# A change to a kernel

A Trainium2 kernel in raw Bass. Each change is traced through the code before it is run; then its result is given, and at the end why.

## The inputs

From the reference program:

~~~python
kernel_name = 'mk_vit_tower_d1_tok_img1024_r4_246456'
~~~

The reference program's inputs, by name, type and shape:

~~~text
x: float32 [64, 96, 96, 3]
L0_tok_W_proj: float32 [256, 768]
L0_tok_b_proj: float32 [256]
L0_tok_pos_emb: float32 [36, 256]
L0_attn_Wq: float32 [256, 1024]
L0_attn_Wk: float32 [256, 1024]
L0_attn_Wv: float32 [256, 1024]
L0_attn_Wb: float32 [256, 8]
L0_attn_Wa: float32 [256, 8]
L0_attn_Wo: float32 [1024, 256]
L0_attn_ln1_w: float32 [256]
L0_attn_ln1_b: float32 [256]
L0_attn_ln2_w: float32 [256]
L0_attn_ln2_b: float32 [256]
L0_attn_W1: float32 [256, 1024]
L0_attn_b1: float32 [1024]
L0_attn_W2: float32 [1024, 256]
L0_attn_b2: float32 [256]
L0_ffn_norm_w: float32 [256]
L0_ffn_router_w: float32 [256, 8]
L0_ffn_w1: float32 [8, 256, 512]
L0_ffn_w3: float32 [8, 256, 512]
L0_ffn_w2: float32 [8, 512, 256]
~~~

## The kernel

This version passes the check below. Parts that the changes do not touch are left out, as marked.

~~~python
from contextlib import ExitStack
import concourse.bass as bass
from concourse import mybir
ALU = mybir.AluOpType
ACT = mybir.ActivationFunctionType
F32 = mybir.dt.float32
F16 = mybir.dt.float16
U32 = mybir.dt.uint32
U16 = mybir.dt.uint16
AX_X = mybir.AxisListType.X
IMAGES = 64
SEQ = 36
D = 256
# ... lines 14 to 16 left out
E, FE = 8, 512
UNIT_IMAGES = 8
UNITS = IMAGES // UNIT_IMAGES
# ... lines 20 to 23 left out
KD = D // 128
# ... lines 25 to 29 left out
LOOPS = 2
L2_EPS = 1e-6
WS = 64.0
OS = 16.0
WCOLS = KD * H * DK
WALL = 6 * WCOLS
# ... lines 36 to 43 stand in the diff
        r_hi r_lo r_loaded0 r_loaded1""".split(),
# ... lines 45 to 58 stand in the diff
    def turn(self, base):
        self.base, self.n = base, 0
    def link(self, ins):
        self.n += 1
        ins.then_inc(self.sem, 1)
# ... lines 64 to 72 left out
def route_constants(nc, pool, m, made):
    nc.gpsimd.memset(m.earlier[:], 1.0).then_inc(made, 1)
    nc.gpsimd.memset(m.all_ones[:], 1.0).then_inc(made, 1)
    nc.gpsimd.memset(m.not_first[:], 1.0).then_inc(made, 1)
    nc.gpsimd.memset(m.ones_row[:], 1.0).then_inc(made, 1)
    exact = dict(allow_small_or_imprecise_dtypes=True)
    nc.gpsimd.iota(m.expert_no[:], [[1, E]], base=0, channel_multiplier=0, **exact).then_inc(made, 1)
    nc.gpsimd.iota(m.by128[:], [[128, IMAGES * SEQ // 128]], base=0, channel_multiplier=0, **exact).then_inc(made, 1)
    nc.gpsimd.iota(m.tile_no[:], [[1, SLOT_TILES]], base=0, channel_multiplier=0, **exact).then_inc(made, 1)
    nc.gpsimd.iota(m.row_no[:], [[1, 128]], base=0, channel_multiplier=0, **exact).then_inc(made, 1)
    nc.gpsimd.iota(m.name_of[:], [[1, 2], [2 * TT, TILES]], base=FIRST_CODE, channel_multiplier=2, **exact).then_inc(made, 1)
    nc.gpsimd.iota(m.spare_row[:], [[128, SLOT_TILES]], base=2 * IMAGES * SEQ, channel_multiplier=1, **exact).then_inc(made, 1)
    pool.wait_ge(made, 10 + ONE)
    nc.gpsimd.affine_select(out=m.earlier[:], in_=m.earlier[:], compare_op=ALU.is_gt, fill=0.0, base=0,
                            pattern=[[1, TT]], channel_multiplier=-1).then_inc(made, 1)
    nc.gpsimd.affine_select(out=m.not_first[:], in_=m.not_first[:], compare_op=ALU.is_gt, fill=0.0, base=0,
                            pattern=[[0, E], [1, TILES]], channel_multiplier=0).then_inc(made, 1)
    pool.wait_ge(made, 12 + ONE)
def phase_tokens(nc, m):
    with ExitStack() as own:
        def sb(name, shape, dt):
            return own.enter_context(nc.sbuf_tensor("t_" + name, shape, dt))
        (x_loaded0, x_loaded1, x_hi, x_lo, tok_ready, tok_taken, var_ready, root_ready, n_ready, nt_ready, nt_scaled, nt_hi, nt_lo,
         order, w_hi, w_lo, *w_loaded) = m.sems["tokens"]
        p_loaded, p_hi, p_lo, s_loaded, s_hi, pos_loaded, consts, made, x0_lo = m.sems["weights"]
        x_loaded = [x_loaded0, x_loaded1]
# ... lines 99 to 112 left out
        def _(sp):
            def bring_x(u):
# ... lines 115 to 120 left out
                sp.dma_start(xin[u % 2][:], m.x[u]).then_inc(x_loaded[u % 2], 16)
            def bring_w(u):
                if u >= 2:
                    sp.wait_ge(w_lo, u - 1)
                sp.dma_start(piece[u % 2][:], m.wqk_in[u]).then_inc(w_loaded[u % 2], 16)
# ... lines 126 to 128 left out
            for dst, src in m.plain[:2]:
                sp.dma_start(dst, src).then_inc(pos_loaded, 16)
            for src, _, _, stage in small:
                sp.dma_start(stage[:], src).then_inc(s_loaded, 16)
            for dst, src in m.plain[2:]:
                sp.dma_start(dst, src).then_inc(consts, 16)
            bring_w(0)
            bring_w(1)
            for phase in ("grams", "mix", "moe"):
                for name, s in zip(SEMAPHORES[phase], m.sems[phase]):
# ... lines 139 to 145 left out
        def _(act):
            def split_x(u):
                act.wait_ge(x_loaded[u % 2], 16 * (u // 2 + 1))
                if u >= 2:
                    act.wait_ge(tok_ready, u - 1)
                nc.scalar.activation(xh[u % 2][:], xin[u % 2][:], ACT.Copy).then_inc(x_hi, 1)
            def weights(u):
                act.wait_ge(w_loaded[u % 2], 16 * (u // 2 + 1))
                nc.scalar.activation(m.wall_hi[:, u * RP:(u + 1) * RP], piece[u % 2][:], ACT.Copy, scale=WS).then_inc(w_hi, 1)
            def split_nt(u):
# ... lines 156 to 160 left out
                for k in range(KD):
                    last = nc.scalar.activation(nts[u % 2][:, k, :], nt_ps[u % 2][:, k, :], ACT.Identity,
                                                scale=m.ln1[:, 0, k:k + 1], bias=m.ln1[:, 1, k:k + 1])
                last.then_inc(nt_scaled, 1)
                act.wait_ge(nt_scaled, u + 1)
                nc.scalar.activation(m.nt_hi[:, u, :, :], nts[u % 2][:], ACT.Copy).then_inc(nt_hi, 1)
            act.wait_ge(p_loaded, 16)
            nc.scalar.activation(m.wp_hi[:], p_stage[:], ACT.Copy, scale=WS).then_inc(p_hi, 1)
# ... lines 169 to 171 left out
            for _, hi, _, stage in small:
                nc.scalar.activation(hi[:], stage[:], ACT.Copy, scale=WS).then_inc(s_hi, 1)
# ... lines 174 to 183 left out
        def _(pool):
# ... lines 185 to 197 left out
            for p in range(2):
                nc.gpsimd.memset(m.qk_hi[p][:], 0.0).then_inc(made, 1)
                nc.gpsimd.memset(m.qk_lo[p][:], 0.0).then_inc(made, 1)
            pool.wait_ge(made, 9)
            lower(1, 0)
            lower(1, 1)
            for u in range(UNITS):
                if u + 2 < UNITS:
                    lower(u + 2, 0)
                pool.wait_ge(var_ready, u + 1)
                nc.gpsimd.tensor_tensor(m.rstd[0:TT, TPU:2 * TPU], m.vareps[0:TT, TPU:2 * TPU], m.minus_half[0:TT, 0:TPU],
                                        ALU.pow).then_inc(root_ready, 1)
# ... lines 210 to 212 left out
                nc.gpsimd.tensor_tensor(m.first_root[0:TT, u, :], m.vareps[0:TT, 0:TPU], m.minus_half[0:TT, 0:TPU], ALU.pow).then_inc(root_ready, 1)
            for g in range(3):
                nc.gpsimd.memset(m.wbd[g][:], 0.0).then_inc(made, 1)
            pool.wait_ge(made, 12)
        @block.tensor
        def _(pe):
# ... lines 219 to 237 left out
            def turn_over(u):
                p = u % 2
                if u == 0:
                    pe.wait_ge(made, 5)
# ... lines 242 to 256 left out
        def _(dve):
            chain = Chain(dve, order)
            chain.turn(0)
            def norms(u):
# ... lines 261 to 263 left out
                nc.vector.scalar_tensor_tensor(m.h[:, u, :], tok_ps[p], 1.0 / WS, m.pos[:], ALU.mult, ALU.add).then_inc(tok_taken, 1)
# ... lines 265 to 275 left out
                if u >= 1:
                    dve.wait_ge(root_ready, 2 * u)
                var = m.first_mv[:, u, :, 1]
                nc.vector.tensor_scalar(m.vareps[:, 0:TPU], var, EPS, None, ALU.add)
                nc.vector.tensor_scalar(m.vareps[:, TPU:2 * TPU], var, 1.0 + EPS, EPS * EPS, ALU.mult, ALU.add).then_inc(var_ready, 1)
# ... lines 281 to 284 left out
                dve.wait_ge(root_ready, 2 * u + 1)
# ... lines 286 to 291 left out
            def split_nt(u):
                dve.wait_ge(nt_hi, u + 1)
                nc.vector.tensor_tensor(m.nt_lo[:, u, :, :], nts[u % 2][:], m.nt_hi[:, u, :, :], ALU.subtract).then_inc(nt_lo, 1)
            def weights(u):
                dve.wait_ge(w_hi, u + 1)
                nc.vector.scalar_tensor_tensor(m.wall_lo[:, u * RP:(u + 1) * RP], piece[u % 2][:], WS, m.wall_hi[:, u * RP:(u + 1) * RP],
                                               ALU.mult, ALU.subtract).then_inc(w_lo, 1)
            dve.wait_ge(p_hi, 1)
            nc.vector.scalar_tensor_tensor(m.wp_lo[:], p_stage[:], WS, m.wp_hi[:], ALU.mult, ALU.subtract).then_inc(p_lo, 1)
            dve.wait_ge(x_hi, 1)
            for half in range(2):
                part = slice(None), slice(KX * half, KX * half + KX)
                nc.vector.tensor_tensor(xl[0][part], xin[0][part], xh[0][part], ALU.subtract).then_inc(x0_lo, 1)
# ... lines 305 to 307 left out
            for _, hi, lo, stage in small:
                nc.vector.scalar_tensor_tensor(lo[:], stage[:], WS, hi[:], ALU.mult, ALU.subtract)
            weights(0)
            for u in range(UNITS):
                norms(u)
            split_nt(UNITS - 1)
            dve.wait_ge(nt_lo, UNITS)
def phase_attend(nc, m):
# ... lines 316 to 322 stand in the diff
    with ExitStack() as own:
        def sb(name, shape, dt):
            return own.enter_context(nc.sbuf_tensor("g_" + name, shape, dt))
        qks = [sb(f"qks{p}", [128, 2, UT], F32) for p in range(2)]
# ... lines 327 to 332 left out
        gram = sb("gram", [128, SEQ, 2 * SEQ], F32)
# ... lines 334 to 338 left out
        square = [sb(f"square{i}", [128, SEQ, SEQ], F32) for i in range(3)]
        mask_alpha, mask_beta, decay = (lambda b: square[2 * b % 3]), (lambda b: square[(2 * b + 1) % 3]), (lambda b: square[(2 * b + 2) % 3])
        at, wt = mask_alpha, mask_beta
        prod = [sb(f"prod{i}", [128, SEQ * SEQ // 8 + SEQ], F32) for i in range(2)]
        w_out = sb("w_out", [128, SEQ, 2 * SEQ], F16)
        r_stage = [w_out[:].rearrange("p s n -> p (s n)").bitcast(F32)[:, p * RP:(p + 1) * RP] for p in range(2)]
# ... lines 345 to 353 left out
        ot_h, ot_l = sb("ot_h", [128, H, UT], F16), sb("ot_l", [128, H, UT], F16)
        nts = m.wp_hi[:].bitcast(F32)[:, 0:KD * UT].rearrange("p (k t) -> p k t", t=UT)
# ... lines 356 to 358 left out
        at_h, at_l = (g[:].rearrange("p a b c -> p (a b c)").bitcast(F16).rearrange("p (f t) -> p f t", t=UT) for g in gsb)
        ht_h, ht_l = (w[0][:, 0:KD * UT].rearrange("p (k t) -> p k t", t=UT) for w in (m.qk_hi, m.qk_lo))
        x2, n_tok = m.pos, m.bproj[:].rearrange("p (j d) -> p j d", d=D)
        out_ps, fed_ps = (m.ps[0:TT, b:b + 2, :].rearrange("p b n -> p (b n)")[:, 0:TPU * D] for b in (6, 4))
# ... lines 363 to 368 stand in the diff
        assert THIRD * 3 == SEQ
        first_root = lambda u: max(1, 2 * u)
        last_root = lambda u: min(2 * u + 3, 2 * UNITS)
        block = own.enter_context(nc.Block())
        @block.tensor
        def _(pe):
            def project(u, h):
# ... lines 376 to 378 left out
                for c, (whi, wlo) in enumerate([(m.wq_hi, m.wq_lo), (m.wk_hi, m.wk_lo)]):
                    terms = [t for k in range(KD) for t in passes(
# ... lines 381 to 429 left out
            def mix(u):
                pe.wait_ge(w_loaded, 128 * u + 128)
                pe.wait_ge(v_hi, ONE + u * VH + VH)
                pe.wait_ge(v_lo, ONE + u * VH + VH)
                for h in range(H):
                    if h < BANKS and u >= 2:
                        pe.wait_ge(a_act, ONE + (u - 2) * FC + FC - BANKS + (h + 2) % BANKS + 1)
# ... lines 437 to 466 left out
            def feed_up(u):
                pe.wait_ge(nt_hi, ONE + u + 1)
                pe.wait_ge(nt_lo, ONE + u + 1)
                for f in range(FC):
# ... lines 471 to 476 left out
                    else:
                        pe.wait_ge(a_act, ONE + u * FC + f - BANKS + 1)
# ... lines 479 to 483 left out
                    last.then_inc(a_ready, 1)
# ... lines 485 to 545 left out
        def _(act):
            def take(u, h):
                if h % 4 == 0 and u >= 1:
                    act.wait_ge(stored[h // 4], u * 128)
                act.wait_ge(gram_ready, ONE + u * H + h + 1)
                nc.scalar.activation(gsb[h // 4][:, h % 4, :, :].rearrange("p c n -> p (c n)"),
                                     m.ps[:, 4 + h % 2, 0:PAIRS * 72], ACT.Copy).then_inc(gram_taken, 1)
            def head(u, h):
# ... lines 554 to 557 left out
                nc.scalar.activation(qks[p][:], m.ps[:, 2 * p:2 * p + 2, 0:UT], ACT.Silu, scale=1.0 / WS).then_inc(qk_act, 1)
# ... lines 559 to 561 left out
                nc.scalar.activation(m.qk_hi[p][:, 0:2 * UT].rearrange("p (c t) -> p c t", c=2), qks[p][:], ACT.Copy).then_inc(qk_hi, 1)
# ... lines 563 to 565 left out
            def bring(i):
                if i >= 2:
                    act.wait_ge(r_lo, ONE + i - 1)
                act.dma_start(r_stage[i % 2], m.rest_in[i]).then_inc(r_loaded[i % 2], 16)
            def rest(i):
                act.wait_ge(r_loaded[i % 2], 16 * (i // 2 + 1))
                at_col = REST0 + i * RP
                nc.scalar.activation(m.wall_hi[:, at_col:at_col + RP], r_stage[i % 2], ACT.Copy, scale=WS).then_inc(r_hi, 1)
                if 1 <= i < REST_PIECES - 1:
                    bring(i + 1)
            def gates(u):
                if u >= 1:
                    act.wait_ge(small_stored, u * 16 * SMALL)
                act.wait_ge(logits_ready, ONE + u + 1)
                nc.scalar.activation(ba_sb[:], m.ps[0:2 * H, 6, 0:UT], ACT.Sigmoid, scale=1.0 / WS).then_inc(gates_taken, 1)
            def values(u, t0, t1):
                for t in range(t0, t1):
# ... lines 583 to 587 left out
                    nc.scalar.activation(vs[half][0:rows, :], m.ps[0:rows, t % BANKS, :], ACT.Silu, scale=1.0 / WS).then_inc(v_act, 1)
# ... lines 589 to 591 left out
                    nc.scalar.activation(v_h[g][0:rows, half * 512:half * 512 + 512], vs[half][0:rows, :], ACT.Copy).then_inc(v_hi, 1)
            def heads(u):
                act.wait_ge(wo_ready, ONE + u)
                for h in range(H):
                    act.wait_ge(o_ready, ONE + u * H + h + 1)
                    nc.scalar.activation(ot_h[:, h, :], m.ps[:, h % BANKS, 0:UT], ACT.Copy, scale=OS / QS).then_inc(o_hi, 1)
            def rows_over(u):
# ... lines 599 to 604 left out
                act.wait_ge(a_ready, ONE + u * FC)
                nc.scalar.activation(ht_h[:], nts, ACT.Copy).then_inc(nt_hi, 1)
            def feed(u):
                act.wait_ge(y_ready, ONE + u)
                for f in range(FC):
                    n = u * FC + f
                    act.wait_ge(a_ready, ONE + n + 1)
                    if n >= 2:
                        act.wait_ge(a_lo, ONE + n - 1)
                    nc.scalar.activation(a_s[f % 2][:], m.ps[:, inner_bank(f), 0:UT], ACT.Gelu, scale=1.0 / WS,
                                         bias=m.b1[:, f:f + 1]).then_inc(a_act, 1)
                    act.wait_ge(a_act, ONE + n + 1)
                    nc.scalar.activation(at_h[:, f, :], a_s[f % 2][:], ACT.Copy).then_inc(a_hi, 1)
            bring(0)
            bring(1)
            head(0, 0)
            head(0, 1)
            for u in range(UNITS):
# ... lines 623 to 633 left out
                if u >= 1:
                    act.wait_ge(small_stored, u * 16 * SMALL)
                nc.scalar.activation(qn_sb[:], sum_ps, ACT.Copy).then_inc(norms_taken, 1)
            values(0, 0, VH)
            heads(0)
# ... lines 639 to 645 stand in the diff
                    values(2, 0, VH // 2)
                rows_over(u)
                if u + 2 < UNITS:
                    values(u + 2, VH // 2 if u == 0 else 0, VH)
                feed(u)
        @block.gpsimd
        def _(pool):
            def prepare(b):
                pool.wait_ge(loaded, 64 * b + 64)
                pool.wait_ge(built, ONE + b)
                nc.gpsimd.tensor_tensor(pool_carry[:], m.minus_half[:, 0:1], m.minus_half[:, 0:1], ALU.mult)
# ... lines 657 to 664 left out
                nc.gpsimd.tensor_tensor(beta_k[:], gate[:, 0, :], rk[b % 2][:, 0, :], ALU.mult).then_inc(inv, 1)
                kk = gram[:, :, SEQ:2 * SEQ]
                nc.gpsimd.tensor_tensor(kk, kk, rk[b % 2][:, 0, :].unsqueeze(1).to_broadcast([128, SEQ, SEQ]), ALU.mult).then_inc(masks, 1)
# ... lines 668 to 676 left out
            def unit_root(nth):
                pool.wait_ge(var_ready, ONE + nth)
                nc.gpsimd.tensor_tensor(m.rstd[0:TT, 0:TPU], m.vareps[0:TT, 0:TPU], m.minus_half[0:TT, 0:TPU], ALU.pow).then_inc(root_ready, 1)
# ... lines 680 to 686 left out
            def values(u):
                for t in range(VH):
# ... lines 689 to 691 left out
                    nc.gpsimd.tensor_tensor(v_l[g][0:rows, half * 512:half * 512 + 512], vs[half][0:rows, :],
                                            v_h[g][0:rows, half * 512:half * 512 + 512], ALU.subtract).then_inc(v_lo, 1)
            route_constants(nc, pool, m, made)
            LATE = BATCHES - 1
            for b in range(LATE):
                prepare(b)
                begin(b)
                if b == 0:
                    pool.wait_ge(r_lo, ONE + REST_PIECES)
                    nc.gpsimd.memset(w_out[:], 0.0).then_inc(cleared, 1)
# ... lines 702 to 720 left out
        def _(dve):
# ... lines 722 to 724 left out
            def low(b, slot):
# ... lines 726 to 729 left out
                nc.vector.tensor_tensor(m.qk_lo[p][:, 0:2 * UT].rearrange("p (c t) -> p c t", c=2), qks[p][:],
                                        m.qk_hi[p][:, 0:2 * UT].rearrange("p (c t) -> p c t", c=2), ALU.subtract).then_inc(qk_lo, 1)
            def rest(i):
                dve.wait_ge(r_hi, ONE + i + 1)
                at_col = REST0 + i * RP
                nc.vector.scalar_tensor_tensor(m.wall_lo[:, at_col:at_col + RP], r_stage[i % 2], WS, m.wall_hi[:, at_col:at_col + RP],
                                               ALU.mult, ALU.subtract).then_inc(r_lo, 1)
# ... lines 737 to 739 left out
            def squares(b):
                dve.wait_ge(loaded, 64 * b + 64)
# ... lines 742 to 760 left out
            def column(b, s):
# ... lines 762 to 773 left out
                if s == 2:
                    dve.wait_ge(order, chain.base + chain.n)
# ... lines 776 to 819 left out
            def solve(b, k, us):
                while k < STEPS and us > 0:
                    us -= step(b, k)
                    k += 1
                return (b, k) if k < STEPS else (b + 1, 0)
            def heads(u):
                for h in range(H):
                    dve.wait_ge(o_hi, ONE + u * H + h + 1)
                    nc.vector.scalar_tensor_tensor(ot_l[:, h, :], m.ps[:, h % BANKS, 0:UT], OS / QS, ot_h[:, h, :],
                                                   ALU.mult, ALU.subtract).then_inc(o_lo, 1)
            def spreads(rows):
# ... lines 831 to 838 left out
                nc.vector.tensor_scalar(m.vareps[:, 0:TPU], m.mv[:, :, 1], EPS, None, ALU.add).then_inc(var_ready, 1)
            def residual(u):
# ... lines 841 to 843 left out
                nc.vector.scalar_tensor_tensor(x2[:], out_ps, 1.0 / (WS * OS), m.n1[:, u, :], ALU.mult, ALU.add).then_inc(x2_taken, 1)
                dve.wait_ge(x2_taken, ONE + u + 1)
                spreads(lambda j: x2[:, j * D:(j + 1) * D])
            def second_norm(u):
                dve.wait_ge(root_ready, ONE + first_root(u))
# ... lines 849 to 853 left out
            def rows_over(u):
                dve.wait_ge(nt_hi, ONE + u + 1)
                nc.vector.tensor_tensor(ht_l[:], nts, ht_h[:], ALU.subtract).then_inc(nt_lo, 1)
            def feed(u):
                for f in range(FC):
                    dve.wait_ge(a_hi, ONE + u * FC + f + 1)
                    nc.vector.tensor_tensor(at_l[:, f, :], a_s[f % 2][:], at_h[:, f, :], ALU.subtract).then_inc(a_lo, 1)
            def rows_done(u):
                dve.wait_ge(h_ready, ONE + 2 * u + 2)
                dve.wait_ge(y_ready, ONE + u + 1)
                nc.vector.scalar_tensor_tensor(m.h[:, u, :], fed_ps, 1.0 / WS, m.h[:, u, :], ALU.mult, ALU.add).then_inc(y_taken, 1)
                dve.wait_ge(y_taken, ONE + u + 1)
                spreads(lambda j: m.h[:, u, j * D:(j + 1) * D])
            def last_norm(u):
                dve.wait_ge(root_ready, ONE + last_root(u))
                for j in range(TPU):
                    nc.vector.scalar_tensor_tensor(m.n1[:, u, j * D:(j + 1) * D], m.h[:, u, j * D:(j + 1) * D], m.mv[:, j, 0:1],
                                                   m.rstd[:, j:j + 1].to_broadcast([TT, D]), ALU.subtract, ALU.mult)
            chain.turn(ONE)
            at_b, at_k = 0, 0
            for b in range(BATCHES):
                for slot in range(SLOTS):
# ... lines 876 to 878 left out
                        rest(REST_SLOTS[n])
                    if N_SLOT <= n < N_SLOT + TILES:
                        plain_norm((n - N_SLOT) // TPU, (n - N_SLOT) % TPU)
                    if b >= 1 and slot == LOADED:
# ... lines 883 to 888 stand in the diff
            heads(0)
            squares(LATE)
# ... lines 891 to 900 stand in the diff
                    rows_over(u)
                if u >= 1:
                    rows_done(u - 1)
                if u + 2 < UNITS:
# ... lines 905 to 907 left out
                if late or u == 0:
                    at_b, at_k = solve(at_b, at_k, 4.5)
                feed(u)
                if u == 0:
# ... lines 912 to 918 stand in the diff
            assert at_b == BATCHES
        @block.sync
        def _(sp):
            def store_unit(u):
                sp.wait_ge(gates_taken, ONE + u + 1)
                for c, dst in enumerate([m.beta_d, m.alpha_d]):
                    sp.dma_start(dst[u].rearrange("i h t -> h i t"),
                                 ba_sb[c * H:(c + 1) * H, :].rearrange("h (i t) -> h i t", t=SEQ)).then_inc(small_stored, 16)
                for b in range(2):
                    sp.wait_ge(gram_taken, ONE + u * H + 4 * b + 4)
                    for par in range(2):
                        dst = m.gram_d[u].rearrange("(c par) h s n -> par h s c n", par=2)
                        for hh in range(4):
                            sp.dma_start(dst[par, 4 * b + hh], gsb[b][64 * par:64 * par + SEQ, hh, :, :]).then_inc(stored[b], 16)
                sp.wait_ge(norms_taken, ONE + u + 1)
                sp.dma_start(m.qn_d[u].rearrange("i h t -> h i t"), qn_sb[:].rearrange("h (i t) -> h i t", t=SEQ)).then_inc(small_stored, 16)
            def load_batch(b):
                sp.wait_ge(small_stored, 32 * SMALL * b + 32 * SMALL)
                sp.wait_ge(stored[0], 256 * b + 256)
                sp.wait_ge(stored[1], 256 * b + 256)
                sp.dma_start(gate[:, 0, :], m.beta_b[b]).then_inc(loaded, 16)
                sp.dma_start(gate[:, 1, :], m.alpha_b[b]).then_inc(loaded, 16)
                sp.dma_start(qn[:], m.qn_b[b]).then_inc(loaded, 16)
                sp.dma_start(gram[:], m.gram_b[b]).then_inc(loaded, 16)
            def store_batch(b):
                sp.wait_ge(mixed, ONE + b + 1)
                sp.dma_start(m.w_b[b], w_out[:]).then_inc(w_stored, 16)
                sp.wait_ge(w_stored, 16 * b + 16)
                sp.sem_inc(w_free, 1)
            def load_unit(u):
                sp.wait_ge(o_ready, ONE + H * u)
                for g, (i0, n) in enumerate(GROUPS):
                    for j in range(n):
                        sp.dma_start(m.wbd[g][SEQ * j:SEQ * (j + 1), :, j, :],
                                     m.w_d[u, i0 + j].rearrange("h s n -> s h n")).then_inc(w_loaded, 16)
            for b in range(BATCHES):
                for v in range(2):
                    store_unit(2 * b + v)
                if b >= 2:
                    store_batch(b - 2)
                    if b == 2:
                        load_unit(0)
                if b >= 1:
                    sp.wait_ge(built, ONE + b)
                load_batch(b)
            for u in range(1, 4):
                load_unit(u)
            store_batch(BATCHES - 2)
# ... lines 967 to 983 stand in the diff
    first_round, last_round = m.round == 1, m.round == LOOPS
    with ExitStack() as own:
        def sb(name, shape, dt):
            return own.enter_context(nc.sbuf_tensor(f"e{m.round}_" + name, shape, dt))
# ... lines 988 to 994 stand in the diff
        stage = [w[:, 0:TPU * D].rearrange("p (j d) -> p j d", d=D) for w in wide]
        yb = [w[:].rearrange("p (j c d) -> p j c d", c=2, d=D) for w in wide]
        scratch = [sb(f"scratch{i}", [TT, D], F32) for i in range(3)]
        zt_h, zt_l = [sb(f"zt_h{i}", [128, KD, UT], F16) for i in range(2)], [sb(f"zt_l{i}", [128, KD, UT], F16) for i in range(2)]
        logit, ex = sb("logit", [TT, TILES, E], F32), sb("ex", [TT, TILES, E], F32)
# ... lines 1000 to 1003 left out
        mask = [sb(f"mask{c}", [TT, E, TILES], F32) for c in range(2)]
        both = sb("both", [TT, E, TILES], F32)
        counts, running = sb("counts", [TT, E, TILES], F32), sb("running", [TT, E, TILES], F32)
        place, chosen = sb("place", [TT, E, TILES], F32), sb("chosen", [TT, E, TILES], F32)
# ... lines 1008 to 1013 stand in the diff
        table = sb("table", [1, SLOT_TILES], mybir.dt.int32)
        TC = 8
        at_row = [sb(f"at_row{i}", [TT, TC, 128], F16) for i in range(2)]
        at_tile = [sb(f"at_tile{i}", [TT, TC, SLOT_TILES], F16) for i in range(2)]
        code = sb("code", [128, SLOT_TILES], F16)
# ... lines 1019 to 1021 left out
        raw = sb("raw", [128, 3, PIECE], F32)
        cut = lambda i, n: raw[:].rearrange("p s n -> p (s n)")[:, i:i + n]
        xs = [cut(p * D, D) for p in range(4)]
        xt_h, xt_l = [sb(f"xt_h{p}", [128, D], F16) for p in range(2)], [sb(f"xt_l{p}", [128, D], F16) for p in range(2)]
        si = [cut(4 * D + p * FE, FE) for p in range(2)]
        g = [cut(4 * D + 2 * FE + p * FE, FE) for p in range(2)]
        assert 4 * D + 4 * FE <= 3 * PIECE
        gt_h, gt_l = sb("gt_h", [128, FE], F16), sb("gt_l", [128, FE], F16)
# ... lines 1030 to 1042 left out
        def _(sp):
# ... lines 1044 to 1048 left out
            for p in range(2):
                sp.wait_ge(scattered[p], 16 * ((Q + 1 - p) // 2) + stood(scattered[p]))
            for u in range(UNITS):
                if u >= 2:
                    sp.wait_ge(used, u - 1 + stood(used))
                sp.dma_start(yb[u % 2], y_rows[u]).then_inc(back[u % 2], 16)
            if last_round:
                for u in range(UNITS):
                    sp.wait_ge(used, u + 1 + stood(used))
                    sp.dma_start(m.out[u], m.h[:, u, :]).then_inc(out_stored, 16)
                sp.wait_ge(out_stored, 16 * UNITS + stood(out_stored))
        @block.gpsimd
        def _(pool):
            pool.wait_ge(sum_ready, 1 + stood(sum_ready))
            nc.gpsimd.tensor_tensor(rms[:], ssv[:], m.minus_half[0:TT, 0:TILES], ALU.pow).then_inc(root_ready, 1)
            if last_round:
# ... lines 1065 to 1075 stand in the diff
            def gather(q):
                if q >= 4:
                    pool.wait_ge(xt_ready, q - 3 + stood(xt_ready))
                nc.gpsimd.indirect_dma_start(xs[q % 4][:], None, m.zn_d,
                                             bass.IndirectOffsetOnAxis(ap=token[:, q:q + 1], axis=0)).then_inc(gathered[q % 4], 16)
            for q in range(4):
                gather(q)
            for q in range(Q):
                if q + 4 < Q:
                    gather(q + 4)
                pool.wait_ge(y_taken, q + 1 + stood(y_taken))
                nc.gpsimd.indirect_dma_start(m.y_d, bass.IndirectOffsetOnAxis(ap=target[:, q:q + 1], axis=0),
                                             ys[q % 2][:], None).then_inc(scattered[q % 2], 16)
            for p in range(2):
                pool.wait_ge(scattered[p], 16 * ((Q + 1 - p) // 2) + stood(scattered[p]))
# ... lines 1091 to 1100 left out
        def _(pe):
# ... lines 1102 to 1138 left out
            def rows_over(q, buf, nth):
                pe.wait_ge(gathered[buf], nth * 16 + 16 + stood(gathered[buf]))
# ... lines 1141 to 1145 left out
            def up(q, p, c, e):
# ... lines 1147 to 1150 left out
                for k in range(KD):
                    for x, w in passes(xt_h[p][:, k * 128:(k + 1) * 128], xt_l[p][:, k * 128:(k + 1) * 128], whi, wlo):
                        last = nc.tensor.matmul(m.ps[:, 2 * p + c, :], x, w[:, bass.ds(e * (KD * FE) + k * FE, FE)],
                                                start=(n == 0), stop=(n == 3 * KD - 1))
                        n += 1
                last.then_inc((up1_ready, up3_ready)[c], 1)
            def inner_over(q, p):
# ... lines 1158 to 1160 left out
                for f in range(FE // 128):
                    last = nc.tensor.transpose(m.ps[:, GT, f * 128:(f + 1) * 128], g[p][:, f * 128:(f + 1) * 128], m.ident[:])
                last.then_inc(gt_ready, 1)
            def down(q, e):
                pe.wait_ge(gt_hi, q + (1 + stood(gt_hi)))
                pe.wait_ge(gt_lo, q + (1 + stood(gt_lo)))
                pe.wait_ge(y_taken, q + stood(y_taken))
                n = 0
                for f in range(FE // 128):
                    for x, w in passes(gt_h[:, f * 128:(f + 1) * 128], gt_l[:, f * 128:(f + 1) * 128], m.e2_hi, m.e2_lo):
                        last = nc.tensor.matmul(m.ps[:, Y, 0:D], x, w[:, bass.ds(e * (FE // 128 * D) + f * D, D)],
                                                start=(n == 0), stop=(n == 3 * FE // 128 - 1))
                        n += 1
# ... lines 1174 to 1180 stand in the diff
            up(0, 0, 0, e0)
            up(0, 0, 1, e0)
            def turn(q, p, e, rows_buf, nth, more_rows, more_up):
                e_next = expert(q + 1) if more_up else None
# ... lines 1185 to 1195 left out
                for r in range(4):
                    e = turn(i * 4 + r, r % 2, e, (r + 2) % 4, i + (r + 2) // 4, True, True)
            e = turn(Q - 3, 0, expert(Q - 3), 2, (Q - 3) // 4, True, True)
            e = turn(Q - 2, 1, e, 0, 0, False, True)
# ... lines 1200 to 1219 stand in the diff
                act.wait_ge(sq_act, u + 1 + stood(sq_act))
            for u in range(UNITS):
                act.wait_ge(zt_ready, u + 1 + stood(zt_ready))
# ... lines 1223 to 1238 stand in the diff
            def gated(q, p):
                act.wait_ge(up1_ready, q + (1 + stood(up1_ready)))
                nc.scalar.activation(si[p][:], m.ps[:, 2 * p, :], ACT.Silu, scale=1.0 / WS).then_inc(silu_ready, 1)
            def body(q, p, i, more_rows, more_up):
                act.wait_ge(gt_ready, q + (1 + stood(gt_ready)))
                act.wait_ge(y_ready, q + stood(y_ready))
                nc.scalar.activation(gt_h[:], m.ps[:, GT, :], ACT.Copy).then_inc(gt_hi, 1)
# ... lines 1246 to 1255 left out
        def _(dve):
            chain = Chain(dve, order)
# ... lines 1258 to 1265 left out
            nc.vector.tensor_scalar(ssv[:], ss[:], 1.0 / D, RMS_EPS, ALU.mult, ALU.add).then_inc(sum_ready, 1)
            dve.wait_ge(root_ready, 1 + stood(root_ready))
# ... lines 1268 to 1277 left out
            for u in range(UNITS):
# ... lines 1279 to 1281 left out
                nc.vector.tensor_tensor(zt_l[u % 2][:], m.ps[:, 2 * (u % 2):2 * (u % 2) + 2, 0:UT], zt_h[u % 2][:], ALU.subtract).then_inc(zt_lo, 1)
# ... lines 1283 to 1296 left out
            nc.vector.tensor_tensor(ex[:], logit[:], top[:, :, 0:1].to_broadcast([TT, TILES, E]), ALU.subtract).then_inc(shifted, 1)
# ... lines 1298 to 1318 left out
            for n, (c, t0) in enumerate(STEPS):
# ... lines 1320 to 1325 left out
                nc.vector.tensor_tensor(at_tile[n % 2][:], at_tile[n % 2][:], m.name_of[:, c, t0:t0 + TC].bitcast(F16).unsqueeze(2).to_broadcast([TT, TC, Q]),
                                        ALU.mult).then_inc(spread_ready, 1)
# ... lines 1328 to 1354 left out
            def rows_in(q, p):
                dve.wait_ge(xt_hi, q + (1 + stood(xt_hi)))
                nc.vector.tensor_tensor(xt_l[p][:], m.ps[:, XT, 0:D], xt_h[p][:], ALU.subtract).then_inc(xt_lo, 1)
            def gated(q, p):
                dve.wait_ge(silu_ready, q + (1 + stood(silu_ready)))
                dve.wait_ge(up3_ready, q + (1 + stood(up3_ready)))
                nc.vector.scalar_tensor_tensor(g[p][:], m.ps[:, 2 * p + 1, :], 1.0 / WS, si[p][:], ALU.mult, ALU.mult).then_inc(g_ready, 1)
            def body(q, p, i, more_rows, more_up):
                dve.wait_ge(gt_hi, q + (1 + stood(gt_hi)))
                nc.vector.tensor_tensor(gt_l[:], m.ps[:, GT, :], gt_h[:], ALU.subtract).then_inc(gt_lo, 1)
# ... lines 1365 to 1368 left out
                if i is not None:
                    dve.wait_ge(scattered[p], i * 16 + stood(scattered[p]))
                dve.wait_ge(y_ready, q + (1 + stood(y_ready)))
                nc.vector.tensor_scalar(ys[p][:], m.ps[:, Y, 0:D], 1.0 / WS, None, ALU.mult).then_inc(y_taken, 1)
# ... lines 1373 to 1376 left out
            if last_round:
                dve.wait_ge(base_ready, 1 + stood(base_ready))
            for u in range(UNITS):
                dve.wait_ge(back[u % 2], 16 * (u // 2 + 1) + stood(back[u % 2]))
                for c in range(2):
# ... lines 1382 to 1386 left out
                    else:
                        ins.then_inc(used, 1)
            m.chained = chain.n
            dve.wait_ge(used, UNITS + stood(used))
    for sem, count in [(sq_act, UNITS), (sum_ready, 1), (root_ready, 1), (zn_ready, UNITS), (zt_ready, UNITS), (zt_hi, UNITS), (zt_lo, UNITS),
# ... lines 1392 to 1401 left out
def build(nc, a, out):
    ctx = ExitStack()
    with ctx:
        m = Memory()
        m.out = out
        def sb(name, shape, dt):
            return ctx.enter_context(nc.sbuf_tensor(name, shape, dt))
        m.x = a["x"]
        m.sems = {k: [ctx.enter_context(nc.semaphore(f"{k}_{n}")) for n in names] for k, names in SEMAPHORES.items()}
# ... lines 1411 to 1416 left out
        m.router_hi, m.router_lo = sb("router_hi", [128, KD * E], F16), sb("router_lo", [128, KD * E], F16)
        m.norm_w = sb("norm_w", [TT, D], F32)
        m.earlier, m.all_ones = sb("earlier", [TT, TT], F32), sb("all_ones", [TT, TT], F32)
        m.expert_no = sb("expert_no", [TT, E], F32)
        m.not_first = sb("not_first", [TT, E, TILES], F32)
        m.by128, m.tile_no, m.ones_row = sb("by128", [TT, IMAGES * SEQ // 128], F32), sb("tile_no", [TT, SLOT_TILES], F32), sb("ones_row", [TT, E], F32)
        m.row_no, m.name_of, m.spare_row = sb("row_no", [TT, 128], F32), sb("name_of", [TT, 2, TILES], U16), sb("spare_row", [128, SLOT_TILES], F32)
        def dram(name, shape, dt):
            return nc.dram_tensor(name, shape, dt, kind="Internal").ap()
        m.gram_d = dram("gram_d", (UNITS, UNIT_IMAGES, H, SEQ, 2 * SEQ), F32)
        m.w_d = dram("w_d", (UNITS, UNIT_IMAGES, H, SEQ, 2 * SEQ), F16)
        m.beta_d, m.alpha_d, m.qn_d = (dram(n, (UNITS, UNIT_IMAGES, H, SEQ), F32) for n in ("beta_d", "alpha_d", "qn_d"))
        batch = "(b v) i h t -> b (v i h) t"
# ... lines 1430 to 1435 stand in the diff
            m.nt_hi, m.nt_lo = sa("nt_hi", [128, UNITS, KD, UT], F16), sa("nt_lo", [128, UNITS, KD, UT], F16)
            m.head_ones = sa("head_ones", [128, H, H], F32)
            m.wbd = [sa(f"wbd{g}", [SEQ * n, H, n, 2 * SEQ], F16) for g, (_, n) in enumerate(GROUPS)]
            m.qk_hi = [sa(f"qk_hi{p}", [128, 2 * UT + 28], F16) for p in range(2)]
            m.qk_lo = [sa(f"qk_lo{p}", [128, 2 * UT + 28], F16) for p in range(2)]
            m.wp_in, m.wba_in, m.router_in = a["wp"], a["wba"], a["router"]
            m.wp_hi, m.wp_lo = (sa("wp_" + n, [128, KP * D], F16) for n in ("hi", "lo"))
            m.wba_hi, m.wba_lo = (sa("wba_" + n, [128, KD * 2 * H], F16) for n in ("hi", "lo"))
            m.first_mv, m.first_root = sa("first_mv", [TT, UNITS, TPU, 2], F32), sa("first_root", [TT, UNITS, TPU], F32)
            m.wqk_in, m.rest_in = a["wqk"], a["rest"]
            m.wall_hi, m.wall_lo = (sa("wall_" + n, [128, WALL], F16) for n in ("hi", "lo"))
# ... lines 1447 to 1452 left out
            m.ln1, m.ln2 = sa("ln1", [128, 2, KD], F32), sa("ln2", [128, 2, KD], F32)
            m.b1 = sa("b1", [128, F // 128], F32)
            m.plain = [(m.pos[:], a["pos"]), (m.bproj[:], a["bproj"]), (m.ln1[:], a["ln1"]),
                       (m.ln2[:], a["ln2"]), (m.b2[:], a["b2"]), (m.b1[:], a["b1"]), (m.norm_w[:], a["norm_w"])]
            phase_tokens(nc, m)
            phase_attend(nc, m)
        with ExitStack() as moe:
# ... lines 1460 to 1466 stand in the diff
            (m.e1_hi, m.e1_lo), (m.e3_hi, m.e3_lo), (m.e2_hi, m.e2_lo) = ([w[:, i * EC:(i + 1) * EC] for w in halves] for i in range(3))
            m.stood = {sem.name: 0 if name.startswith(DMA_SEMAPHORES) else ONE for name, sem in zip(SEMAPHORES["moe"], m.sems["moe"])}
            for m.round in range(1, LOOPS + 1):
                phase_moe(nc, m)
def kernel(x, L0_tok_W_proj, L0_tok_b_proj, L0_tok_pos_emb, L0_attn_Wq, L0_attn_Wk, L0_attn_Wv, L0_attn_Wb, L0_attn_Wa,
# ... lines 1472 to 1482 left out
    def experts(w):
        w = np.asarray(w)
        return np.ascontiguousarray(w.reshape(E, -1, 128, w.shape[2]).transpose(2, 0, 1, 3).reshape(128, -1))
# ... lines 1486 to 1512 left out
~~~

## The check

Each version is built for the chip and then run in the instruction-level simulator with its race detector on. The run must end, and the outputs must be finite and agree with the reference within bounds. A version can fail by a data race, a semaphore race, a deadlock, NaN or inf, wrong values, a read of memory that it has not written, or a refusal by the build. The simulator fills memory that was never written with NaN and refuses most reads of bytes that still belong to an earlier tile. The race detector takes semaphore waits and drains, with what follows from them, as order. Queue order serves between TensorE's matmuls and transposes, except in the row-tile case below; on another engine it does not order a compute instruction's write after an earlier compute instruction's read, whatever the distance. It also counts as data races, when nothing orders them, two engines on one PSUM bank and 32-partition quadrant, reads included; two matmuls from different row tiles of one tiling mode into one bank and quadrant; and two Pool instructions in which different Q7 cores both read or both write the same 16 partitions, the cores being counted from each operand's start partition. A wait on an engine's compute instruction covers its earlier compute instructions. Most reads of SBUF or PSUM bytes last written under another tensor's name are refused, padding included.

## Change 1, to the kernel above

~~~diff
--- before.py
+++ after.py
@@ -36,8 +36,10 @@
 RP = 512
 QK_PIECES, REST_PIECES = 2 * WCOLS // RP, 4 * WCOLS // RP
 QS = 256.0
+PIECES = 24
+PIECE = 3 * E * KD * FE // PIECES
 ONE = 1
-DMA_SEMAPHORES = ("gathered", "scattered", "back", "stored", "out_stored", "small_stored", "w_stored", "w_loaded", "x_loaded", "loaded", "r_loaded")
+DMA_SEMAPHORES = ("gathered", "scattered", "back", "stored", "out_stored", "small_stored", "w_stored", "w_loaded", "x_loaded", "e_loaded", "e_stored", "loaded", "r_loaded")
 SEMAPHORES = {
     "grams": """qk_ready qk_act qk_hi qk_lo sq_ready sq_used gram_ready gram_taken logits_ready gates_taken norms_taken
         sums inv masks cleared order built solved mixed w_free stored0 stored1 small_stored loaded w_stored
@@ -45,14 +47,15 @@
     "tokens": """x_loaded0 x_loaded1 x_hi x_lo tok_ready tok_taken var_ready root_ready n_ready nt_ready nt_scaled nt_hi nt_lo
         order w_hi w_lo w_loaded0 w_loaded1""".split(),
     "mix": """w_loaded v_ready v_act v_hi v_lo o_ready o_hi o_lo wo_ready x2_taken h_ready n_ready nt_ready nt_scaled nt_hi nt_lo
-        a_ready a_act a_hi a_lo y_ready y_taken order var_ready root_ready made""".split(),
+        a_ready a_act a_hi a_lo y_ready y_taken order var_ready root_ready made
+        e_hi e_lo e_loaded0 e_loaded1 e_loaded2 e_stored0 e_stored1 e_stored2""".split(),
     "weights": "p_loaded p_hi p_lo s_loaded s_hi pos_loaded consts made x0_lo".split(),
 }
 SEMAPHORES["moe"] = """sq_act sum_ready root_ready zn_ready zt_ready zt_hi zt_lo logit_ready shifted exp_ready
         order picked counted spread_ready spread_used places_ready gathered0 gathered1 gathered2 gathered3 xt_ready xt_hi
         xt_lo up1_ready up3_ready silu_ready g_ready gt_ready gt_hi gt_lo y_ready y_taken scattered0 scattered1 back0 back1
         used stored0 stored1 base_ready out_stored
-        w_split w_lo w_loaded0 w_loaded1 w_loaded2""".split()
+        w_loaded""".split()
 class Chain:
     def __init__(self, engine, sem):
         self.engine, self.sem, self.base, self.n = engine, sem, 0, 0
@@ -316,7 +319,8 @@
     (qk_ready, qk_act, qk_hi, qk_lo, sq_ready, sq_used, gram_ready, gram_taken, logits_ready, gates_taken,
      norms_taken, sums, inv, masks, cleared, order, built, solved, mixed, w_free, stored0, stored1, small_stored, loaded, w_stored, r_hi, r_lo, *r_loaded) = m.sems["grams"]
     (w_loaded, v_ready, v_act, v_hi, v_lo, o_ready, o_hi, o_lo, wo_ready, x2_taken, h_ready, n_ready, nt_ready, nt_scaled, nt_hi, nt_lo,
-     a_ready, a_act, a_hi, a_lo, y_ready, y_taken, mix_order, var_ready, root_ready, made) = m.sems["mix"]
+     a_ready, a_act, a_hi, a_lo, y_ready, y_taken, mix_order, var_ready, root_ready, made, e_hi, e_lo, *e_sems) = m.sems["mix"]
+    e_loaded, e_stored = e_sems[0:3], e_sems[3:6]
     m.var_ready, m.root_ready = var_ready, root_ready
     m.roots_per_turn = 2
     stored = [stored0, stored1]
@@ -363,6 +367,11 @@
         nt_ps = m.ps[:, 6:8, 0:UT]
         FC = F // 128
         VH = len(GROUPS) * 2
+        whole = lambda t: t[:].rearrange("p a b -> p (a b)")
+        e_raw = [whole(gram)[:, 0:PIECE], whole(gram)[:, PIECE:2 * PIECE], whole(square[2])[:, 0:PIECE]]
+        e_high, e_low = ([w[:, c * PIECE:(c + 1) * PIECE] for w in (whole(square[0]).bitcast(F16), whole(square[1]).bitcast(F16), whole(w_out))]
+                         for c in range(2))
+        E_UNITS = {4: (0, 3, 7), 5: (7, 10, 14), 6: (14, 17, 21), 7: (21, 24, 24)}
         EARLY = 6
         BANKS = 4
         inner_bank = lambda f: (f + 2) % BANKS
@@ -639,7 +648,15 @@
             values(1, 0, VH)
             for p in range(2):
                 act.wait_ge(stored[p], UNITS * 128)
+            def expert_hi(t):
+                act.wait_ge(e_loaded[t % 3], 16 * (t // 3 + 1))
+                if t >= 3:
+                    act.wait_ge(e_stored[t % 3], 32 * (t // 3))
+                nc.scalar.activation(e_high[t % 3], e_raw[t % 3], ACT.Copy, scale=WS).then_inc(e_hi, 1)
             for u in range(UNITS):
+                if u in E_UNITS:
+                    for t in range(E_UNITS[u][0], E_UNITS[u][2]):
+                        expert_hi(t)
                 if u + 1 < UNITS:
                     heads(u + 1)
                 if u == 0:
@@ -883,6 +900,9 @@
                         squares(b - 1)
                     if b * SLOTS + slot >= (at_b + 1) * SLOTS + READY:
                         at_b, at_k = solve(at_b, at_k, SLOT_US)
+            def expert_lo(t):
+                dve.wait_ge(e_hi, ONE + t + 1)
+                nc.vector.scalar_tensor_tensor(e_low[t % 3], e_raw[t % 3], WS, e_high[t % 3], ALU.mult, ALU.subtract).then_inc(e_lo, 1)
             LATE = BATCHES - 1
             rows_chain.turn(ONE)
             at_b, at_k = solve(at_b, at_k, 6.0)
@@ -891,10 +911,16 @@
             at_b, at_k = solve(at_b, at_k, 7.0)
             for u in range(UNITS):
                 late = at_b == LATE and u >= 2
+                if u in E_UNITS:
+                    for t in range(E_UNITS[u][0], E_UNITS[u][1]):
+                        expert_lo(t)
                 residual(u)
                 if u == 0:
                     heads(1)
                 second_norm(u)
+                if u in E_UNITS:
+                    for t in range(E_UNITS[u][1], E_UNITS[u][2]):
+                        expert_lo(t)
                 if 1 <= u < UNITS - 1:
                     heads(u + 1)
                 if u + 2 >= UNITS:
@@ -912,7 +938,7 @@
                     at_b, at_k = solve(at_b, at_k, 10.0)
                     assert at_b == LATE
                 elif at_b == LATE:
-                    at_b, at_k = solve(at_b, at_k, 6.5)
+                    at_b, at_k = solve(at_b, at_k, 6.5 if u < SOLVE_UNITS else 10.5)
                 assert u < SOLVE_UNITS or at_b > LATE
             rows_done(UNITS - 1)
             last_norm(UNITS - 1)
@@ -967,17 +993,32 @@
             for u in range(4, 6):
                 load_unit(u)
             store_batch(BATCHES - 1)
-            for u in range(6, UNITS):
-                load_unit(u)
+            def expert_in(t):
+                if t >= 3:
+                    sp.wait_ge(e_lo, ONE + t - 2)
+                sp.dma_start(e_raw[t % 3], m.experts[t]).then_inc(e_loaded[t % 3], 16)
+            def expert_out(t):
+                sp.wait_ge(e_lo, ONE + t + 1)
+                sp.dma_start(m.ehi_d[:, t, :], e_high[t % 3]).then_inc(e_stored[t % 3], 16)
+                sp.dma_start(m.elo_d[:, t, :], e_low[t % 3]).then_inc(e_stored[t % 3], 16)
+            for t in range(3):
+                expert_in(t)
+            for u, (t0, _, t1) in E_UNITS.items():
+                for t in range(t0, t1):
+                    expert_out(t)
+                    if t + 3 < PIECES:
+                        expert_in(t + 3)
+                if u + 2 < UNITS:
+                    load_unit(u + 2)
+            for p in range(3):
+                sp.wait_ge(e_stored[p], 32 * (PIECES // 3))
 SLOT_US = 1.9
-SOLVE_UNITS = 4
+SOLVE_UNITS = 3
 FIRST_CODE = 1024
 RMS_EPS = 1e-6
 GATE_EPS = 1e-9
 SLOT_TILES = (2 * IMAGES * SEQ + E * 127) // 128
 ROWS = SLOT_TILES * 128
-PIECES = 24
-PIECE = 3 * E * KD * FE // PIECES
 def phase_moe(nc, m):
     sems = m.sems["moe"]
     stood = lambda sem: m.stood[sem.name]
@@ -988,7 +1029,7 @@
         (sq_act, sum_ready, root_ready, zn_ready, zt_ready, zt_hi, zt_lo, logit_ready, shifted, exp_ready, order, picked, counted,
          spread_ready, spread_used, places_ready, gathered0, gathered1, gathered2, gathered3, xt_ready, xt_hi, xt_lo,
          up1_ready, up3_ready, silu_ready, g_ready, gt_ready, gt_hi, gt_lo, y_ready, y_taken, scattered0, scattered1,
-         back0, back1, used, stored0, stored1, base_ready, out_stored, w_split, w_lo, *w_loaded) = sems
+         back0, back1, used, stored0, stored1, base_ready, out_stored, w_loaded) = sems
         gathered, scattered, back, zn_stored = [gathered0, gathered1, gathered2, gathered3], [scattered0, scattered1], [back0, back1], [stored0, stored1]
         ss, ssv, rms = sb("ss", [TT, TILES], F32), sb("ssv", [TT, TILES], F32), sb("rms", [TT, TILES], F32)
         wide = [sb(f"wide{i}", [TT, TPU * 2 * D], F32) for i in range(2)]
@@ -1008,6 +1049,7 @@
         slot_f, slot_i = sb("slot_f", [TT, 2, TILES], F32), sb("slot_i", [TT, 2, TILES], U32)
         part_i, row_f, tile_f = sb("part_i", [TT, 2, TILES], U32), sb("row_f", [TT, 2, TILES], F32), sb("tile_f", [TT, 2, TILES], F32)
         TPE = IMAGES * SEQ // 128
+        PARTS = 4
         more = sb("more", [TT, E, TPE], F32)
         tiles, upto, before = sb("tiles", [TT, E], F32), sb("upto", [TT, E], F32), sb("before", [TT, E], F32)
         past, tab = sb("past", [1, SLOT_TILES, E], F32), sb("tab", [1, SLOT_TILES], F32)
@@ -1065,11 +1107,6 @@
                 for u in range(UNITS):
                     last = nc.gpsimd.tensor_tensor(m.h[:, u, :], m.h[:, u, :], m.n1[:, u, :], ALU.add)
                 last.then_inc(base_ready, 1)
-            if first_round:
-                for t in range(PIECES):
-                    pool.wait_ge(w_split, 2 * t + 2 + stood(w_split))
-                    nc.gpsimd.tensor_tensor(m.experts_lo[:, t, :], raw[:, t % 3, :], m.experts_hi[:, t, :], ALU.subtract).then_inc(w_lo, 1)
-                pool.wait_ge(w_lo, PIECES + stood(w_lo))
             for b in range(2):
                 pool.wait_ge(zn_stored[b], 16 * UNITS // 2 + stood(zn_stored[b]))
             pool.wait_ge(places_ready, 1 + stood(places_ready))
@@ -1174,7 +1211,7 @@
                 last.then_inc(y_ready, 1)
             pe.wait_ge(places_ready, 1 + stood(places_ready))
             if first_round:
-                pe.wait_ge(w_lo, PIECES + stood(w_lo))
+                pe.wait_ge(w_loaded, 16 * 2 * PARTS)
             for q in range(2):
                 rows_over(q, q, 0)
             e0 = expert(0)
@@ -1200,20 +1237,11 @@
             turn(Q - 1, 0, e, 0, 0, False, False)
         @block.scalar
         def _(act):
-            def bring(t):
-                if t >= 3:
-                    act.wait_ge(w_lo, t - 2 + stood(w_lo))
-                act.dma_start(raw[:, t % 3, :], m.experts[t]).then_inc(w_loaded[t % 3], 16)
-            def split(t):
-                act.wait_ge(w_loaded[t % 3], 16 * (t // 3 + 1) + stood(w_loaded[t % 3]))
-                nc.scalar.activation(m.experts_hi[:, t, :], raw[:, t % 3, :], ACT.Copy, scale=WS).then_inc(w_split, 1)
-                act.wait_ge(w_split, 2 * t + 1 + stood(w_split))
-                nc.scalar.activation(raw[:, t % 3, :], raw[:, t % 3, :], ACT.Copy, scale=WS).then_inc(w_split, 1)
-                if t >= 1 and t + 2 < PIECES:
-                    bring(t + 2)
             if first_round:
-                for t in range(3):
-                    bring(t)
+                n = PIECES // PARTS
+                for c in range(PARTS):
+                    for dst, src in ((m.experts_hi, m.ehi_d), (m.experts_lo, m.elo_d)):
+                        act.dma_start(dst[:, c * n:(c + 1) * n, :], src[:, c * n:(c + 1) * n, :]).then_inc(w_loaded, 16)
             for u in range(UNITS):
                 last = nc.scalar.activation(scratch[2][:], m.n1[:, u, 2 * D:3 * D], ACT.Square, accum_out=ss[:, u * TPU + 2:u * TPU + 3])
                 last.then_inc(sq_act, 1)
@@ -1223,16 +1251,8 @@
                 if u >= 2:
                     act.wait_ge(logit_ready, u - 1 + stood(logit_ready))
                 nc.scalar.activation(zt_h[u % 2][:], m.ps[:, 2 * (u % 2):2 * (u % 2) + 2, 0:UT], ACT.Copy).then_inc(zt_hi, 1)
-                if first_round:
-                    split(u)
-            if first_round:
-                for t in range(UNITS, PIECES // 2):
-                    split(t)
             act.wait_ge(shifted, 1 + stood(shifted))
             nc.scalar.activation(ex[:], ex[:], ACT.Exp).then_inc(exp_ready, 1)
-            if first_round:
-                for t in range(PIECES // 2, PIECES):
-                    split(t)
             def rows_in(q, p):
                 act.wait_ge(xt_ready, q + (1 + stood(xt_ready)))
                 nc.scalar.activation(xt_h[p][:], m.ps[:, XT, 0:D], ACT.Copy).then_inc(xt_hi, 1)
@@ -1430,6 +1450,8 @@
         m.gram_b = m.gram_d.rearrange("(b v) i h s n -> b (v i h) s n", v=2)
         m.w_b = m.w_d.rearrange("(b v) i h s n -> b (v i h) s n", v=2)
         m.beta_b, m.alpha_b, m.qn_b = (t.rearrange(batch, v=2) for t in (m.beta_d, m.alpha_d, m.qn_d))
+        m.experts = a["experts"]
+        m.ehi_d, m.elo_d = (dram(n, (128, PIECES, PIECE), F16) for n in ("ehi_d", "elo_d"))
         with ExitStack() as att:
             def sa(name, shape, dt):
                 return att.enter_context(nc.sbuf_tensor(name, shape, dt))
@@ -1460,7 +1482,6 @@
             def sm(name, shape, dt):
                 return moe.enter_context(nc.sbuf_tensor(name, shape, dt))
             m.zn_d, m.y_d = dram("zn_d", (IMAGES * SEQ, D), F32), dram("y_d", (2 * IMAGES * SEQ + ROWS, D), F32)
-            m.experts = a["experts"]
             m.experts_hi, m.experts_lo = (sm("experts_" + n, [128, PIECES, PIECE], F16) for n in ("hi", "lo"))
             halves = [w.rearrange("p t n -> p (t n)") for w in (m.experts_hi, m.experts_lo)]
             EC = E * KD * FE
~~~

### Trace

1. The diff in order.
- Constants: PIECES and PIECE move to the top; DMA_SEMAPHORES gains e_loaded and e_stored.
- SEMAPHORES: "mix" gains eight names; "moe" loses w_split, w_lo and w_loaded0..2 and gains w_loaded.
- phase_attend: unpacking; views e_raw, e_high, e_low on gram, square[0..2] and w_out; the table E_UNITS.
- ACT gains expert_hi, DVE gains expert_lo, the late solve budget becomes 10.5, and SP gains expert_in and expert_out with load_unit(6) and (7) interleaved; SOLVE_UNITS goes from 4 to 3.
- phase_moe: unpacking, PARTS = 4, Pool's subtract loop removed, PE waits on w_loaded, ACT loads finished halves from ehi_d and elo_d.
- build: experts is bound earlier and two DRAM tensors are added.

2. Shapes. PIECE = 3*8*2*512/24 = 1024. gram has 36*72 = 2592 fp32, so columns 0:2048 fit. square[2] has 1296 fp32, so 1024 fit. square[0] and square[1] as fp16 have 2592 columns and w_out has 2592; two halves of 1024 fit. The new views add no SBUF. E, KD and FE are defined before the moved constants. `m.ehi_d[:, t, :]` is [128, 1024], matching its source.

3. Semaphores. The groups hold 29 + 18 + 34 + 9 + 42 = 132 names, below the 256 in the Trainium skill's overview. e_hi and e_lo are waited with ONE, while e_loaded, e_stored and w_loaded carry DMA prefixes and are waited from 0. `m.stood` follows the same prefix rule. Lines 139 to 145, which add the ONE, are left out. The moe unpacking has w_loaded last, as the list does.

4. Is the memory free when expert_in(0) starts? SP first runs store_batch(3): `sp.wait_ge(mixed, ONE + b + 1)`, the w_out store, then `sp.wait_ge(w_stored, 16 * b + 16)` = 64. The store has therefore finished reading w_out. Batch 3 uses square[0] as at, square[1] as wt and square[2] as decay; its result comes after them. gram was already releasable at `built`, as the load of a following batch shows. The lines that increment mixed are left out; nothing printed shows an engine on those squares after it. Feed, value and head buffers ran from unit 0 while batch 3 was being solved, so they cannot share these bytes.

5. Ring of three, t = 0, 3, 23. expert_in(3) waits e_lo >= 2, so lo(0) has read e_raw[0], and hi(0) preceded it through e_hi. expert_hi(3) waits e_stored[0] >= 32: both stores of piece 0 landed. Those stores were issued after lo(0), so overwriting e_high[0] is ordered after DVE's read. expert_lo(3) overwrites e_low[0] after e_hi, hence after the same store wait. For t = 23, e_loaded[2] reaches 128 and the hi waits e_stored[2] >= 224. SP finally waits 32*8 = 256 on each. At no time are two rounds in flight on one slot, so the DMA page's warning about shared partial counts is met.

6. Can unit 4 deadlock? ACT runs hi(0..6) before heads(5). hi(6) needs expert_in(6), issued after expert_out(3), which needs lo(3). DVE runs lo(0..2), residual(4), second_norm(4), then lo(3..6). If PE needed heads(5) before giving residual(4) its output, the cycle would close. PE's order is partly left out, but DVE's order both before and after places residual(4) before heads(5). Mix(5) has 8 heads in 4 bank slots and its later heads need o_lo from heads(5), so PE must deliver unit 4's projection without finishing mix(5). heads(4) ran in unit 3 on both engines. The cycle does not form.

7. Do the interleaved loads close a cycle? expert_in(7), (8), (9) follow expert_out(4), (5), (6), all before load_unit(6). That load waits o_ready >= 49, meaning mix(5) complete; ACT's heads(5) follows hi(6), which is obtainable by step 6. Unit 5: hi(10) needs expert_in(10), after load_unit(6), whose demand ACT already served in unit 4. load_unit(7) waits 57; heads(6) follows hi(13), which needs lo(10), which follows residual(5), served by heads(5). Unit 6 has hi(14..20): loads 14 to 16 precede load_unit(7), and 17 follows expert_out(14). Unit 7 has 21 to 23 with no load_unit. DVE's lo(21) waits on ACT, which has finished feed(6) because DVE's own feed(6) waited on every a_hi. All advance.

8. Does batch 3 finish in time? The new assertion wants at_b > LATE at the end of u = 3. Budgets after unit 0 are 6.5, 4.5 + 6.5, then 4.5 + 10.5, 32.5 in all plus any remainder of unit 0. The old code allowed 39.5 through unit 4. STEPS in phase_attend and the costs of step are left out, so the total cannot be formed. If it finishes, `mixed` is issued before DVE's lo(0), and SP reaches expert_in(0) after load_unit(5), whose 41 is met in unit 3.

9. Removed moe blocks. The waits on w_lo and w_split go with raw's split. Was Pool's w_lo wait guarding the gathers into xs, which alias raw? The only other users of xs's columns of raw were bring, split and the subtract; all are gone, so nothing remains to guard. Did PE's w_lo wait order PSUM reuse? Round two never had it and runs the same bank sequence behind places_ready, so the remaining waits carry it.

10. New loads. ACT issues 4*2 = 8 DMAs of 16, and PE waits for 128, the exact total, so no subset can satisfy it. experts_hi and experts_lo are written under their own names before PE reads. ehi_d and elo_d are written by SP's stores, all awaited before the attend block ends; the moe block is a later one. No late store can overtake that read.

11. Legality and values. ACT Copy with scale WS reads fp32 and writes fp16; DVE `raw * WS - hi` is the form already used for wall_lo. Both sit in SBUF over 128 partitions. The same high and low halves result. Left-out lines 1392 to 1401 might name a removed semaphore; nothing printed says so.

12. Weighing. No certain fault appears. The open points are the solve assertion and the unseen origin of `mixed`. The riskiest new access is expert_hi writing square[0] and w_out over batch 3's data, closed by SP's waits on mixed and w_stored ahead of expert_in. The forecast is a pass.

Verdict before the run: it passes the check (chance of passing: 82 in 100).

### Result

The version passed the check. It also gave the right result on a Trainium2 chip.

## Why change 1 passed

A near version deadlocked:

~~~text
DeadlockException: Deadlock detected!
simulate(): machine quiescent with 12 timeline(s) still parked — deadlock:
  Core 0: SP waits for DVE, DVE waits for ACT, ACT waits for SP.
  The program has branches, so an instruction said to be still to come may never run.
  Core 0: SP is stuck at I-10910 (DMACopy, kernel.py:971): grams_mixed (Sem118) is 4 and must be >= 5. DVE I-10353 (TensorScalarPtr, kernel.py:809) would add 1, but comes 70 instructions after I-10235, where DVE is stuck.
[cut]
~~~

From that version to this one:

~~~diff
--- before.py
+++ after.py
@@ -939,5 +939,5 @@
                     assert at_b == LATE
                 elif at_b == LATE:
-                    at_b, at_k = solve(at_b, at_k, 6.5)
+                    at_b, at_k = solve(at_b, at_k, 6.5 if u < SOLVE_UNITS else 10.5)
                 assert u < SOLVE_UNITS or at_b > LATE
             rows_done(UNITS - 1)
@@ -1014,5 +1014,5 @@
                 sp.wait_ge(e_stored[p], 32 * (PIECES // 3))
 SLOT_US = 1.9
-SOLVE_UNITS = 4
+SOLVE_UNITS = 3
 FIRST_CODE = 1024
 RMS_EPS = 1e-6
~~~

The weak place is the join between batch 3's solve and the expert split. SP issues `expert_in(0)` only after `store_batch(BATCHES - 1)`, which waits for `mixed` >= ONE + 3 + 1 = 5. ACT's `expert_hi(0)` waits for that load, and DVE's `expert_lo(0)`, at the head of unit 4, waits for `e_hi`. DVE must therefore finish the solve before unit 4.

Two lines keep this: the budget `6.5 if u < SOLVE_UNITS else 10.5`, and `assert u < SOLVE_UNITS or at_b > LATE` with `SOLVE_UNITS = 3`, which forces completion by the end of unit 3. After unit 0 the budgets are 6.5 + 11 + 15 = 32.5.

The near version gave 6.5 + 11 + 11 = 28.5 by that point, and its assertion first demanded completion at unit 4. Its message shows SP at `grams_mixed` 4 needing 5, and the DVE instruction that would add 1 coming 70 instructions after I-10235. I-10235 is likely `expert_lo(0)`, waiting for ACT, which waits for SP. DVE's in-order queue cannot reach the later increment.

The deciding rule comes from the code's order and waits, confirmed by the message.

The trace in hindsight. The forecast was right. Step 8 decided it: "If it finishes, `mixed` is issued before DVE's lo(0)". Its budgets, 32.5 and 39.5, recount correctly, but it left completion conditional and did not spell out the cycle of SP, DVE and ACT that lateness closes. Step 6 asked about deadlock in unit 4 only through PE and the heads.

Step 12 chose another risk, the overwrite of batch 3's squares and `w_out`.

Steps 3, 4, 6, 8 and 11 leaned on left-out lines. The pass settles that the solve's steps fit the new budgets and the assertion held, and that no removed semaphore name broke the build. The chip run gave the right result too.

To carry over. When work that waits on another engine is inserted into an in-order queue already carrying deferred work, check that every increment needed to start that outside chain stands earlier in the same queue, and that any build-time assertion tests completion before the inserted wait.
